# A change to a kernel

A Trainium2 kernel in raw Bass. Each change is traced through the code before it is run; then its result is given, and at the end why.

## The inputs

From the reference program:

~~~python
kernel_name = 'mk_vit_tower_d1_tok_img256_r4_719273'
~~~

The reference program's inputs, by name, type and shape:

~~~text
x: float32 [64, 1, 84, 84]
L0_tok_W: float32 [7, 64]
L0_tok_b: float32 [64]
L0_attn_Q: float32 [8, 32, 64]
L0_attn_K: float32 [8, 32, 64]
L0_attn_VO: float32 [8, 64, 64]
L0_ffn_gamma: float32 [64]
L0_ffn_beta: float32 [64]
L0_ffn_Wr: float32 [64, 8]
L0_ffn_br: float32 [8]
L0_ffn_W1: float32 [8, 64, 128]
L0_ffn_b1: float32 [8, 128]
L0_ffn_W2: float32 [8, 128, 64]
L0_ffn_b2: float32 [8, 64]
~~~

## The kernel

This version passes the check below. Parts that the changes do not touch are left out, as marked.

~~~python
import concourse.bass as bass
from concourse import mybir
from contextlib import ExitStack
F32 = mybir.dt.float32
F32R = mybir.dt.float32r
BF16 = mybir.dt.bfloat16
ALU = mybir.AluOpType
ACT = mybir.ActivationFunctionType
AX = mybir.AxisListType
IMGS, PX, T, D = 64, 84, 64, 64
GRID = 8
HEADS, R = 8, 32
EXPERTS, HID = 8, 128
HALVES, PAIRS = 2, 16
NPAIR = HALVES * PAIRS
GP = 4
GCOL = GP * 2 * T
NG = NPAIR // GP
TOK = IMGS * T
MAPS = 7
FROWS = 64
QCOL = 512
NQ = TOK // (2 * QCOL)
EPS = 1e-5
BIG = -3.0e38
MAGIC = 0x5F3759DF
I32 = mybir.dt.int32
BUSY = (3, 10, 9, 9)
X_BANKS = (0, 1, 2, 3, 5, 6, 7, 5)
def vit_block(nc, x, tok_w, tok_b, wq, wk, wvo, gamma, beta, wr, br, w1, b1, w2, b2,
              ops_c, square_c, pick_c, out):
    ctx = ExitStack()
    with ctx:
        def sb(name, shape, dt=F32):
            return ctx.enter_context(nc.sbuf_tensor(name, shape, dt))
        def sem(name):
            return ctx.enter_context(nc.semaphore(name))
# ... lines 38 to 70 left out
        xT = sb("xT", [128, TOK], F32R)
        xfT = sb("xfT", [128, TOK], F32R)
        mean = sb("mean", [128, 8 * NQ])
        var = sb("var", [128, 8 * NQ])
# ... lines 75 to 90 left out
        rs = sb("rs", [128, 2, HEADS])
        oT = sb("oT", [128, NPAIR * T])
        w1_s = sb("w1_s", [128, EXPERTS * HID])
        w1a = sb("w1a", [128, EXPERTS * HID], F32R)
        w1b = sb("w1b", [128, EXPERTS * HID], F32R)
        b1_s = sb("b1_s", [HID, EXPERTS])
        b1f = sb("b1f", [HID, EXPERTS])
        w2_s = sb("w2_s", [HID, EXPERTS, D])
        b2_s = sb("b2_s", [24, D])
        b2r = sb("b2r", [24, D])
        b2p = sb("b2p", [24, 3, D], BF16)
        wr_s = sb("wr_s", [128, EXPERTS])
        wrab = sb("wrab", [128, 2 * EXPERTS], F32R)
        br_s = sb("br_s", [128, EXPERTS])
        brf = sb("brf", [128, EXPERTS])
        lg = sb("lg", [128, 16, EXPERTS])
        lg2 = sb("lg2", [128, 16, EXPERTS])
        oh1 = sb("oh1", [128, 16, EXPERTS])
        oh2 = sb("oh2", [128, 16, EXPERTS])
        ca = sb("ca", [128, 16, EXPERTS])
        top1 = sb("top1", [128, 16])
        top2 = sb("top2", [128, 16])
        at = sb("at", [128, 16])
        lead = sb("lead", [128, 2, 16])
        g1 = sb("g1", [128, 16])
        g2 = sb("g2", [128, 16])
        gp = sb("gp", [128, 16, 3, EXPERTS], BF16)
        gT = sb("gT", [24, TOK], BF16)
        gTs = sb("gTs", [24, 2 * QCOL], BF16)
        banks = ctx.enter_context(nc.psum_tensor("banks", [128, 8, 512], F32))
        ps = [banks[:, b, :] for b in range(8)]
        VPB, TB, OB, SIDE = ps[4], ps[5], ps[6], ps[7]
        YB = ps[6]
        ld_x = [sem(f"ld_x{c}") for c in range(4)]
        ld_row, ld_con, ld_tok, ld_att, ld_ffn, ld_ffp = (sem(n) for n in ("ld_row", "ld_con", "ld_tok", "ld_att", "ld_ffn", "ld_ffp"))
        busy_sb = sem("busy_sb")
        zeroed, consts, wtok_sb, wprep, bias_mm, bias_sb = (sem(n) for n in ("zeroed", "consts", "wtok_sb", "wprep", "bias_mm", "bias_sb"))
        t0_mm, t0_act, t0_dve, t1_mm, t1_act, t1_dve = (sem(n) for n in ("t0_mm", "t0_act", "t0_dve", "t1_mm", "t1_act", "t1_dve"))
        ft_mm, ft_sb, mean_mm, h_mm, h_sb = (sem(n) for n in ("ft_mm", "ft_sb", "mean_mm", "h_mm", "h_sb"))
        qk_mm, qk_half, qk_sb = sem("qk_mm"), sem("qk_half"), sem("qk_sb")
        dve_step = sem("dve_step")
        centred, squared, normed, part1, part2 = (sem(n) for n in ("centred", "squared", "normed", "part1", "part2"))
        xt_mm, xt_act, xt_dve = sem("xt_mm"), sem("xt_act"), sem("xt_dve")
        x_mm, x_sb, prep_mm, prep_sb = sem("x_mm"), sem("x_sb"), sem("prep_mm"), sem("prep_sb")
        s_mm, mx_done, s_sub, e_done, sm_done, r_done, p_norm = (sem(n) for n in (
            "s_mm", "mx_done", "s_sub", "e_done", "sm_done", "r_done", "p_norm"))
        t_mm, t_sb, v_mm, v_sb, o_mm, o_sb = (sem(n) for n in ("t_mm", "t_sb", "v_mm", "v_sb", "o_mm", "o_sb"))
        side_mm, side_free = sem("side_mm"), sem("side_free")
        join_mm, join_sb, mean_sb, lg_sb, pool_step = (sem(n) for n in ("join_mm", "join_sb", "mean_sb", "lg_sb", "pool_step"))
        rstd_sb, gates_mm, gates_sb = sem("rstd_sb"), sem("gates_mm"), sem("gates_sb")
        lead_v, lead_t, gate_sp = sem("lead_v"), sem("lead_t"), sem("gate_sp")
        gts_sb, u_mm, g_mm, hid_sb, hw_sb, y_mm, y_sb, yt_mm, h_out, stored = (sem(n) for n in (
            "gts_sb", "u_mm", "g_mm", "hid_sb", "hw_sb", "y_mm", "y_sb", "yt_mm", "h_out", "stored"))
        block = ctx.enter_context(nc.Block())
        def halfs(t, f):
            return t[:, 2 * f:2 * f + 2].rearrange("p k a j e -> p (k a j) e")
        def centre(engine, f):
            c = slice(16 * f, 16 * f + 16)
            return engine.tensor_tensor(halfs(xc, f), halfs(h, f), mean[:, c].unsqueeze(2).to_broadcast([128, 16, D]), ALU.subtract)
        def apply(engine, f):
            c = slice(16 * f, 16 * f + 16)
            return engine.tensor_tensor(halfs(sq, f), halfs(xc, f), rstd[:, c].unsqueeze(2).to_broadcast([128, 16, D]), ALU.mult)
        def second_part(engine, f):
            c = slice(16 * f, 16 * f + 16)
            return engine.tensor_tensor(x12[:, c, 1, :], halfs(sq, f), x12[:, c, 0, :], ALU.subtract)
        def gates(engine, link, f):
            up = lambda ap: ap.unsqueeze(2).to_broadcast([128, 16, EXPERTS])
            engine.wait_ge(lead_t, f + 1)
            engine.tensor_scalar(g1[:, :], lead[:, 1, :], 0.5, 0.5, ALU.mult, ALU.add)
            link(engine.tensor_scalar(g2[:, :], lead[:, 1, :], -0.5, 0.5, ALU.mult, ALU.add))
            engine.tensor_tensor(oh1[:, :, :], oh1[:, :, :], up(g1[:, :]), ALU.mult)
            link(engine.tensor_tensor(oh2[:, :, :], oh2[:, :, :], up(g2[:, :]), ALU.mult))
            link(engine.tensor_tensor(oh1[:, :, :], oh1[:, :, :], oh2[:, :, :], ALU.add))
        def gate_parts(engine, link):
            link(engine.tensor_copy(gp[:, :, 0, :], oh1[:, :, :]))
            link(engine.tensor_tensor(oh2[:, :, :], oh1[:, :, :], gp[:, :, 0, :], ALU.subtract))
            link(engine.tensor_copy(gp[:, :, 1, :], oh2[:, :, :]))
            engine.tensor_tensor(gp[:, :, 2, :], oh2[:, :, :], gp[:, :, 1, :], ALU.subtract).then_inc(gate_sp, 1)
        def attention(slot, side):
            with slot.engine.Fori(0, NG // 4) as i:
                for q in range(2):
                    for p in range(GP):
                        slot(i * 2 + q, q, p, i * (2 * GP) + (q * GP + p), 2)
            for g in range(NG // 2, NG):
                for p in range(GP):
                    slot(g, g % 2, p, g * GP + p, min(2, NG - 1 - g))
                    side(0, (g - NG // 2) * GP + p)
        def feed_forward(step, side, before_loop=lambda: None):
            for k in range(NQ // 2):
                step(k, lambda n: side(1, 8 * k + n))
            before_loop()
            with step.engine.Fori(NQ // 2, NQ) as k:
                step(k, lambda n: None)
        def on(engine):
            def mark(f):
                f.engine = engine
                return f
            return mark
# ... lines 189 to 206 left out
        def _(pool):
# ... lines 208 to 222 left out
            steps = [0]
            def link(ins):
                steps[0] += 1
                ins.then_inc(pool_step, 1)
                pool.wait_ge(pool_step, steps[0])
            pool.wait_ge(ld_ffn, 16 * 4)
            pool.tensor_copy(pick[:, :, :], pick_f[:, :, :]).then_inc(wprep, 1)
            pool.wait_ge(ld_ffp, 16 * 11)
            link(pool.tensor_copy(b2p[:, 0, :], b2_s[:, :]))
            link(pool.tensor_tensor(b2r[:, :], b2_s[:, :], b2p[:, 0, :], ALU.subtract))
            link(pool.tensor_copy(b2p[:, 1, :], b2r[:, :]))
            pool.tensor_tensor(b2p[:, 2, :], b2r[:, :], b2p[:, 1, :], ALU.subtract).then_inc(wprep, 1)
            pool.wait_ge(mean_sb, 1)
            pool.wait_ge(h_sb, 2)
            centre(pool, 1).then_inc(centred, 1)
            def norm(n, b):
                pool.wait_ge(r_done, n + 1)
                pool.tensor_tensor(
                    pn[:, b, :].rearrange("p (q o u) -> p o q u", o=2, u=T),
                    ex[:, b, :].rearrange("p (o q u) -> p o q u", o=2, u=T),
                    rs[:, b, :].rearrange("p (o q) -> p o q", o=2).unsqueeze(3).to_broadcast([128, 2, 4, T]),
                    ALU.mult).then_inc(p_norm, 1)
            norm(0, 0)
            @on(pool)
            def slot(g, gb, p, n, left):
                if p < GP - 1 or left >= 1:
                    norm(n + 1, (p + 1) % 2)
# ... lines 250 to 259 left out
        def _(act):
# ... lines 261 to 267 left out
            for c in (1, 3):
                act.wait_ge(t0_mm, c + 1)
                act.activation(t0[:, 4 * c:4 * c + 4, :].rearrange("p m w -> p (m w)"), ps[c][:, 0:4 * PX], ACT.Copy).then_inc(t0_act, 1)
            for c in (1, 3):
                act.wait_ge(t1_mm, c + 1)
                act.activation(t1[:, :, 4 * c:4 * c + 4, :].rearrange("w r m i -> w m r i"),
                               ps[4 + c][0:PX, :].rearrange("w (m r i) -> w m r i", m=4, i=GRID), ACT.Copy).then_inc(t1_act, 1)
            def residual(f):
                for a in range(2):
                    act.wait_ge(h_mm, 2 * f + a + 1)
                    if f == 0:
                        act.wait_ge(centred, a + 1)
                    act.activation(h[:, 2 * f:2 * f + 2, a, :, :], ps[2 + 2 * f + a][:, :].rearrange("p (q j e) -> p q j e", q=2, e=D),
                                   ACT.Copy).then_inc(h_sb, 1)
            def squares(f, count):
                act.wait_ge(centred, count)
                act.activation(halfs(sq, f), halfs(xc, f), ACT.Square).then_inc(squared, 1)
            def first_part(f, count):
                act.wait_ge(normed, count)
                act.activation(x12[:, 16 * f:16 * f + 16, 0, :].bitcast(F32R), halfs(sq, f), ACT.Copy).then_inc(part1, 1)
            def xt_out(c):
                act.wait_ge(xt_mm, c + 1)
                f, q, a = c // 4, (c // 2) % 2, c % 2
                act.activation(
                    xT[:, :].rearrange("p (f m a j i) -> p f a j m i", f=2, m=PAIRS, a=2, i=GRID)[:, f, a, 4 * q:4 * q + 4],
                    ps[X_BANKS[c]][:, :].rearrange("p (j m i) -> p j m i", j=4, i=GRID), ACT.Copy).then_inc(xt_act, 1)
            squares(0, 2)
            residual(1)
            residual(0)
            act.wait_ge(qk_mm, 1)
            act.activation(qk1[:, :], ps[6][:, :], ACT.Copy, scale=1.0 / 8.0).then_inc(qk_half, 1)
            squares(1, 3)
            first_part(0, 1)
            xt_out(1)
            xt_out(3)
            def x_twice(g, gb):
                act.wait_ge(x_mm, g + 1)
                act.activation(xd[:, gb, :], SIDE[:, :], ACT.Copy).then_inc(x_sb, 1)
            def prep(k, gb, q, bank=VPB):
                act.wait_ge(prep_mm, k + 1)
                act.activation(gq[:, gb, q, :], bank[:, :], ACT.Copy).then_inc(prep_sb, 1)
            def exps(n, b):
                act.wait_ge(s_sub, n + 1)
                act.activation(ex[:, b, :], sc[:, b, :], ACT.Exp).then_inc(e_done, 1)
            def values(n, b):
                act.wait_ge(v_mm, n + 1)
                act.activation(vv[:, b].rearrange("p a q e -> p (a q e)"), VPB[:, :], ACT.Copy).then_inc(v_sb, 1)
            x_twice(0, 0)
            for k in range(6):
# ... lines 317 to 325 left out
            def slot(g, gb, p, n, left):
                act.wait_ge(t_mm, n + 1)
                act.activation(pT[:, p % 2, :], TB[:, :], ACT.Copy).then_inc(t_sb, 1)
                if p == 0 and left >= 1:
                    x_twice(g + 1, 1 - gb)
                if p < GP - 1 or left >= 1:
                    values(n + 1, (p + 1) % 2)
                if isinstance(n, int):
                    between(0, n - NPAIR // 2)
                if p < 2 and left >= 1:
                    prep(n + 6, 1 - gb, p + 2)
                if p >= 2 and left >= 2:
                    prep(n + 6, gb, p - 2)
                if p < 2 or left >= 1:
                    exps(n + 2, p % 2)
                if p == GP - 1:
                    act.wait_ge(o_mm, g + 1)
                    act.activation(
                        oT[:, :].rearrange("p (j c) -> p j c", j=GRID)[:, :, bass.ds(g * (GP * GRID), GP * GRID)].rearrange("p j (m i) -> p j m i", i=GRID),
                        OB[:, 0:GP * T].rearrange("p (m j i) -> p j m i", m=GP, j=GRID), ACT.Copy).then_inc(o_sb, 1)
            def input_out(f, c):
                act.wait_ge(side_mm, 6 * f + 1 + c)
                act.activation(xfT[:, f * 2048 + c * 512:f * 2048 + c * 512 + 512], SIDE[:, :], ACT.Copy).then_inc(side_free, 1)
            def lead_out(f):
                act.wait_ge(lead_v, f + 1)
                act.activation(lead[:, 1, :], lead[:, 0, :], ACT.Tanh, scale=0.5).then_inc(lead_t, 1)
            def gates_out(f):
                act.wait_ge(side_mm, 6 * f + 6)
                act.activation(gT[:, f * 2048:f * 2048 + 1024], SIDE[0:24, :].bitcast(BF16), ACT.Copy).then_inc(side_free, 1)
            def side(f, step):
                if step == (2, 1)[f]:
                    squares(f, 4 + f)
                if f == 1 and step == 5:
                    first_part(1, 4)
                first = (6, 7)[f]
                if first <= step < first + 4:
                    input_out(f, step - first)
                if f == 1 and step == 13:
                    lead_out(1)
                if f == 0 and step == 14:
                    gates_out(0)
                if f == 0 and step == 15:
                    units(0, 0)
                if f == 1 and step == 15:
                    gates_out(1)
            def between(f, step):
                if step == 5:
                    first_part(0, 3)
                if step == 13:
                    lead_out(0)
            def units(k, n):
                for a in range(2):
                    b = 2 * (n % 2) + a
                    act.wait_ge(u_mm, k * 16 + (2 * n + a + 1))
                    act.activation(hid[:, b, :], ps[b][:, :], ACT.Gelu, bias=b1f[:, n:n + 1]).then_inc(hid_sb, 1)
            attention(slot, side)
            @on(act)
            def step(k, side):
                for n in range(EXPERTS):
                    if n or not (isinstance(k, int) and k == 0):
                        units(k, n)
                    side(n)
                act.wait_ge(y_mm, k * 8 + 8)
                act.activation(yT[:, :], YB[:, :], ACT.Copy).then_inc(y_sb, 1)
            feed_forward(step, side)
        @block.vector
        def _(dve):
            steps = [0]
            def link(ins):
                steps[0] += 1
                ins.then_inc(dve_step, 1)
                dve.wait_ge(dve_step, steps[0])
            def rsqrt(y, v, half_v, t, first, last):
                if first == 0:
                    dve.tensor_scalar(half_v, v, -0.5, None, ALU.mult)
                    link(dve.tensor_scalar(y.bitcast(I32), v.bitcast(I32), 1, None, ALU.logical_shift_right))
                    link(dve.tensor_scalar(y.bitcast(I32), y.bitcast(I32), -1.0, float(MAGIC), ALU.mult, ALU.add))
                for _ in range(first, last):
                    link(dve.tensor_tensor(t, y, y, ALU.mult))
                    link(dve.tensor_tensor(t, t, half_v, ALU.mult))
                    link(dve.scalar_tensor_tensor(y, t, 1.5, y, op0=ALU.add, op1=ALU.mult))
            def weights(part):
                if part == 0:
                    dve.wait_ge(ld_ffn, 16 * 4)
                    dve.wait_ge(ld_ffp, 16 * 11)
                    link(dve.tensor_scalar(w1a[:, :], w1_s[:, :], gam[:, :], None, ALU.mult))
                    dve.scalar_tensor_tensor(w1b[:, :], w1_s[:, :], gam[:, :], w1a[:, :].bitcast(F32),
                                             op0=ALU.mult, op1=ALU.subtract).then_inc(wprep, 1)
                if part == 1:
                    link(dve.tensor_scalar(wrab[:, 0:EXPERTS], wr_s[:, :], gam[:, :], None, ALU.mult))
                    dve.scalar_tensor_tensor(wrab[:, EXPERTS:2 * EXPERTS], wr_s[:, :], gam[:, :], wrab[:, 0:EXPERTS].bitcast(F32),
                                             op0=ALU.mult, op1=ALU.subtract).then_inc(wprep, 1)
                if part == 2:
                    dve.wait_ge(bias_mm, 1)
                    dve.tensor_tensor(b1f[:, :], b1_s[:, :], ps[7][:, 128:136], ALU.add).then_inc(bias_sb, 1)
                    dve.tensor_tensor(brf[:, :], br_s[:, :], ps[7][:, 136:144], ALU.add).then_inc(bias_sb, 1)
            dve.memset(busy[:, :], 1.0).then_inc(busy_sb, 1)
            dve.wait_ge(ld_con, 16)
            dve.tensor_copy(identb[:, :], ident[:, :]).then_inc(consts, 1)
            dve.tensor_copy(fold[:, :], fold_f[:, :]).then_inc(consts, 1)
            dve.wait_ge(ld_tok, 64)
            link(dve.reduce_sum(wavg[:, :], wrep[:, :], axis=AX.X))
            link(dve.tensor_scalar(wavg[:, :], wavg[:, :], 1.0 / D, None, ALU.mult))
            dve.tensor_scalar(wmean[:, :], mask[:, :], wavg[:, :], None, ALU.mult).then_inc(wtok_sb, 1)
            dve.tensor_tensor(wtok[:, :, :], wrep[:, :].unsqueeze(1).to_broadcast([128, GRID, D]),
                              mask[:, :].unsqueeze(2).to_broadcast([128, GRID, D]), ALU.mult).then_inc(wtok_sb, 1)
            for c in (0, 2):
                dve.wait_ge(t0_mm, c + 1)
                dve.tensor_copy(t0[:, 4 * c:4 * c + 4, :].rearrange("p m w -> p (m w)"), ps[c][:, 0:4 * PX]).then_inc(t0_dve, 1)
            for c in (0, 2):
# ... lines 436 to 446 left out
            for a in range(2):
                    dve.wait_ge(h_mm, a + 1)
                    for q in range(2):
                        k = q
                        ins = dve.tensor_tensor(
                            xc[:, k, a, :, :], ps[2 + a][:, 256 * q:256 * q + 256].rearrange("p (j e) -> p j e", j=4),
                            mean[:, 8 * k + 4 * a:8 * k + 4 * a + 4].unsqueeze(2).to_broadcast([128, 4, D]), ALU.subtract)
                    ins.then_inc(centred, 1)
            def scale(f, count, one_eps, eps):
                c = slice(16 * f, 16 * f + 16)
                dve.wait_ge(squared, count)
                link(dve.reduce_sum(var[:, c], halfs(sq, f), axis=AX.X))
                link(dve.tensor_scalar(var[:, c], var[:, c], one_eps / D, eps, ALU.mult, ALU.add))
            def newton(f, first=0, last=3):
                c = slice(16 * f, 16 * f + 16)
                rsqrt(rstd[:, c], var[:, c], hvar[:, c], tmp[:, c], first, last)
            def xt_out(c):
                dve.wait_ge(xt_mm, c + 1)
                f, q, a = c // 4, (c // 2) % 2, c % 2
                dve.tensor_copy(
                    xT[:, :].rearrange("p (f m a j i) -> p f a j m i", f=2, m=PAIRS, a=2, i=GRID)[:, f, a, 4 * q:4 * q + 4],
                    ps[X_BANKS[c]][:, :].rearrange("p (j m i) -> p j m i", j=4, i=GRID)).then_inc(xt_dve, 1)
# ... lines 469 to 475 left out
            dve.scalar_tensor_tensor(qk2[:, :], ps[6][:, :], 1.0 / 8.0, qk1[:, :].bitcast(F32),
                                     op0=ALU.mult, op1=ALU.subtract).then_inc(qk_sb, 1)
            xt_out(0)
            xt_out(2)
            weights(2)
            newton(1)
            apply(dve, 1).then_inc(normed, 1)
            def less_max(n, b):
                dve.wait_ge(s_mm, n + 1)
                raw = banks[:, 2 * b:2 * b + 2, 0:256].rearrange("p o (q u) -> p o q u", u=T)
                peak = mx[:, b, :].rearrange("p (o q) -> p o q", o=2)
                dve.reduce_max(peak, raw, axis=AX.X).then_inc(mx_done, 1)
                dve.wait_ge(mx_done, n + 1)
                dve.tensor_tensor(sc[:, b, :].rearrange("p (o q u) -> p o q u", o=2, u=T), raw,
                                  peak.unsqueeze(3).to_broadcast([128, 2, 4, T]), ALU.subtract).then_inc(s_sub, 1)
            def sums(n, b):
                dve.wait_ge(e_done, n + 1)
                dve.reduce_sum(sm[:, b, :], ex[:, b, :].rearrange("p (h u) -> p h u", u=T), axis=AX.X).then_inc(sm_done, 1)
                dve.wait_ge(sm_done, n + 1)
                dve.reciprocal(rs[:, b, :], sm[:, b, :]).then_inc(r_done, 1)
# ... lines 496 to 503 left out
            def slot(g, gb, p, n, left):
                if p < GP - 1 or left >= 1:
                    sums(n + 1, (p + 1) % 2)
                if isinstance(n, int):
                    between(n - NPAIR // 2)
                if p < 2 or left >= 1:
                    less_max(n + 2, p % 2)
            def largest(src, onehot, top):
                link(dve.reduce_max(top[:, :], src[:, :, :], axis=AX.X))
                link(dve.tensor_tensor(onehot[:, :, :], src[:, :, :], top[:, :].unsqueeze(2).to_broadcast([128, 16, EXPERTS]), ALU.is_equal))
            def first_of(onehot):
                link(dve.tensor_tensor(ca[:, :, :], onehot[:, :, :], rev[:, :].unsqueeze(1).to_broadcast([128, 16, EXPERTS]), ALU.mult))
                link(dve.reduce_max(at[:, :], ca[:, :, :], axis=AX.X))
                link(dve.tensor_tensor(onehot[:, :, :], ca[:, :, :], at[:, :].unsqueeze(2).to_broadcast([128, 16, EXPERTS]), ALU.is_equal))
            def join(f, q):
                k = 2 * f + q
                bank = SIDE if f == 0 else ps[4 + q]
                dve.wait_ge(join_mm, k + 1)
                hk = h[:, k].rearrange("p a j e -> p j a e")
                dve.tensor_tensor(hk, hk, bank[:, :].rearrange("p (j a e) -> p j a e", j=4, e=D), ALU.add).then_inc(join_sb, 1)
            def means(f):
                c = slice(16 * f, 16 * f + 16)
                dve.wait_ge(join_sb, 2 * f + 2)
                link(dve.reduce_sum(mean[:, c], halfs(h, f), axis=AX.X))
                dve.tensor_scalar(mean[:, c], mean[:, c], 1.0 / D, None, ALU.mult).then_inc(mean_sb, 1)
            def gates_out(f):
                dve.wait_ge(gates_mm, f + 1)
                dve.tensor_copy(gT[:, f * 2048 + 1024:f * 2048 + 2048], (YB, SIDE)[f][0:24, :].bitcast(BF16)).then_inc(gates_sb, 1)
            def variance(f):
                scale(f, 3 + f, 1.0 + EPS, EPS * EPS)
            def top_one(f):
                dve.wait_ge(side_mm, 6 * f + 5)
                E3 = [128, 16, EXPERTS]
                two = SIDE[:, 0:256].rearrange("p (s c n) -> p s c n", c=2, n=EXPERTS)
                link(dve.tensor_tensor(lg[:, :, :], two[:, :, 0, :], brf[:, :].unsqueeze(1).to_broadcast(E3), ALU.add))
                dve.tensor_tensor(lg[:, :, :], lg[:, :, :], two[:, :, 1, :], ALU.add).then_inc(lg_sb, 1)
                dve.wait_ge(lg_sb, f + 1)
                largest(lg, oh1, top1)
            def top_two():
                link(dve.scalar_tensor_tensor(lg2[:, :, :], oh1[:, :, :], BIG, lg[:, :, :], op0=ALU.mult, op1=ALU.add))
                largest(lg2, oh2, top2)
            def lead_of():
                first_of(oh2)
                dve.tensor_tensor(lead[:, 0, :], top1[:, :], top2[:, :], ALU.subtract).then_inc(lead_v, 1)
            def between(step):
                if step == 1:
                    join(0, 1)
                if step == 2:
                    dve.wait_ge(mean_sb, 2)
                    centre(dve, 0).then_inc(centred, 1)
                if step == 3:
                    variance(0)
# ... lines 556 to 558 left out
                    top_one(0)
                if step == 12:
                    top_two()
                if step == 14:
                    gate_parts(dve, link)
            def side(f, step):
                if f == 0:
                    if step == 0:
                        join(0, 0)
                    if step == 1:
                        means(0)
                    if step == 3:
                        newton(0, 0, 1)
                    if step == 4:
                        apply(dve, 0).then_inc(normed, 1)
                    if step == 5:
                        dve.wait_ge(part1, 3)
                        second_part(dve, 0).then_inc(part2, 1)
                    if step in (7, 8):
                        weights(step - 7)
                    if step == 11:
                        first_of(oh1)
                    if step == 12:
                        lead_of()
                    if step == 13:
                        gates(dve, link, 0)
                else:
                    if step == 1:
                        variance(1)
                    if step == 2:
                        newton(1, 0, 1)
                    if step == 3:
                        newton(1, 1, 3)
                        dve.sem_inc(rstd_sb, 1)
                    if step == 11:
                        top_one(1)
                        first_of(oh1)
                    if step == 12:
                        top_two()
                        lead_of()
            attention(slot, side)
            def result(k, done):
                dve.wait_ge(yt_mm, done)
                hk = h[:, :, :, :, :].rearrange("p k a j e -> p (k a j e)")[:, bass.ds(k * 512, 512)].rearrange(
                    "p (a j e) -> p j a e", a=2, e=D)
                dve.tensor_tensor(hk, hk, ps[7][:, :].rearrange("p (j a e) -> p j a e", j=4, e=D), ALU.add).then_inc(h_out, 1)
            def stage(k):
                dve.tensor_copy(gTs[:, :], gT[:, bass.ds(k * (2 * QCOL), 2 * QCOL)]).then_inc(gts_sb, 1)
            dve.wait_ge(side_free, 5)
            stage(0)
            join(1, 0)
# ... lines 610 to 613 left out
            def step(k, side):
                if not (isinstance(k, int) and k == 0):
                    dve.wait_ge(y_mm, k * 8)
                    if isinstance(k, int):
                        dve.wait_ge(gates_sb, 1)
                    stage(k)
                for n in range(EXPERTS):
                    for a in range(2):
# ... lines 622 to 624 left out
                        if n >= 2:
                            dve.wait_ge(y_mm, k * 8 + (n - 1))
                        dve.tensor_tensor(hw[:, b, :], hid[:, b, :], ps[4 + a][:, :], ALU.mult).then_inc(hw_sb, 1)
                    if n == 0 and not (isinstance(k, int) and k == 0):
                        result(k - 1, k)
                    side(n)
            def second_gates():
                gates_out(1)
                dve.wait_ge(side_free, 10)
                dve.wait_ge(gates_sb, 2)
            feed_forward(step, side, second_gates)
            result(NQ - 1, NQ)
        @block.tensor
        def _(pe):
            def keep_busy(count, bank=ps[7]):
                for _ in range(count):
                    pe.matmul(bank[:, :], busy[:, :], busy[:, :].unsqueeze(1).to_broadcast([128, 4, 128]), start=True, stop=True)
            pe.wait_ge(busy_sb, 1)
            pe.wait_ge(ld_row, 16)
            for c in range(4):
# ... lines 645 to 667 left out
            for m in range(4):
                f, a = m // 2, m % 2
                last = pe.matmul(ps[6 * f][:, 8 * a:8 * a + 8], feat[64 * f:64 * f + 64, 128 * a:128 * a + 128],
                                 wmean[64 * f:64 * f + 64, :], start=True, stop=True)
            last.then_inc(mean_mm, 1)
            for m in range(4):
                f, a = m // 2, m % 2
                pe.matmul(ps[2 + m][:, :], feat[64 * f:64 * f + 64, 128 * a:128 * a + 128],
                          wtok[64 * f:64 * f + 64, :, :].rearrange("k j e -> k (j e)"), start=True, stop=True).then_inc(h_mm, 1)
            pe.wait_ge(ld_att, 80)
            pe.wait_ge(mean_sb, 1)
            for hd in range(HEADS):
                last = pe.matmul(ps[6][:, hd * D:(hd + 1) * D], k_s[:, hd, :, :], q_s[:, hd, :], start=True, stop=True)
            last.then_inc(qk_mm, 1)
            keep_busy(BUSY[1])
            pe.wait_ge(ld_ffn, 16 * 4)
            pe.wait_ge(ld_ffp, 16 * 11)
            for n in range(EXPERTS):
                pe.matmul(ps[7][:, 128 + n:129 + n], w1_s[0:D, n * HID:(n + 1) * HID], bet[0:D, :], start=True, stop=True)
            pe.matmul(ps[7][:, 136:144], bet[0:D, :].to_broadcast([D, 128]), wr_s[0:D, :], start=True, stop=True).then_inc(bias_mm, 1)
            def x_turned(c):
                bank = ps[X_BANKS[c]]
                for j in range(4):
                    last = pe.transpose(bank[:, 128 * j:128 * j + 128], x12[:, 4 * c + j, :, :].rearrange("p a e -> p (a e)"), ident[:, :])
                last.then_inc(xt_mm, 1)
            pe.wait_ge(h_sb, 4)
# ... lines 694 to 700 left out
            def x_twice(g):
                pe.matmul(SIDE[:, :], fold[:, :], xT[:, bass.ds(g * GCOL, GCOL)], start=True, stop=True).then_inc(x_mm, 1)
            def prep(g, q, bank=VPB):
                cols = xT[:, bass.ds(g * GCOL, GCOL)]
                w = slice(128 * q, 128 * q + 128)
                pe.matmul(bank[:, :], qk1[:, w], cols, start=True, stop=False)
                pe.matmul(bank[:, :], qk2[:, w], cols, start=False, stop=True).then_inc(prep_mm, 1)
            def scores(n, gb, p, b):
                for o, a in ((0, 0), (1, 1), (1, 0), (0, 1)):
                    t0 = 128 * p + 64 * a
                    last = pe.matmul(banks[64 * a:64 * a + 64, 2 * b + o, 0:256], xd[64 * o:64 * o + 64, gb, t0:t0 + 64],
                                     gq[64 * o:64 * o + 64, gb, :, t0:t0 + 64], start=True, stop=True)
                last.then_inc(s_mm, 1)
            def values(n, gb, p):
                for a in range(2):
                    for o in range(2):
                        t0 = 128 * p + 64 * a
                        last = pe.matmul(VPB[64 * o:64 * o + 64, 256 * a:256 * a + 256], xd[64 * o:64 * o + 64, gb, t0:t0 + 64],
                                         vo[64 * o:64 * o + 64, :, :].rearrange("p q e -> p (q e)"), start=True, stop=True)
                last.then_inc(v_mm, 1)
            pe.wait_ge(bias_sb, 2)
# ... lines 722 to 742 left out
            def slot(g, gb, p, n, left):
                total = NPAIR
                if isinstance(n, int):
                    pe.wait_ge(prep_sb, min(n + 6, total))
                else:
                    pe.wait_ge(prep_sb, n + 6)
                if p == 2 and left >= 1:
                    pe.wait_ge(x_sb, g + 2)
                pe.wait_ge(v_sb, n + 1)
# ... lines 752 to 754 left out
                last.then_inc(t_mm, 1)
                if isinstance(n, int) and n == NPAIR // 2 + 1:
                    outputs(0, 1)
                if p == 0 and left >= 1:
                    if isinstance(n, int) and n > NPAIR // 2:
                        pe.wait_ge(join_sb, 2)
                        if n - NPAIR // 2 == 8:
                            pe.wait_ge(side_free, 2)
                    x_twice(g + 1)
                if p < GP - 1:
                    values(n + 1, gb, p + 1)
                elif left >= 1:
                    values(n + 1, 1 - gb, 0)
                if p < 2:
                    scores(n + 2, gb, p + 2, p % 2)
                elif left >= 1:
                    scores(n + 2, 1 - gb, p - 2, p % 2)
                if (p < 2 and left >= 1) or left >= 2:
                    pe.wait_ge(v_sb, n + 2)
                    prep(g + 1 if p < 2 else g + 2, (p + 2) % 4)
                pe.wait_ge(t_sb, n + 1)
                for q in range(4):
                    for a in range(2):
                        last = pe.matmul(OB[64 * a:64 * a + 64, T * p:T * p + T], vv[:, p % 2, a, q, :],
                                         pT[:, p % 2, 128 * q + 64 * a:128 * q + 64 * a + 64], start=q == 0, stop=q == 3)
                if p == GP - 1:
                    last.then_inc(o_mm, 1)
            def outputs(f, q):
                if f == 0 and q == 0:
                    pe.wait_ge(x_sb, NG // 2 + 2)
                if q == 0:
                    pe.wait_ge(o_sb, 4 * f + 4)
                if f == 0 and q == 1:
                    pe.wait_ge(join_sb, 1)
                bank = SIDE if f == 0 else ps[4 + q]
                for j in range(4):
                    c = 256 * (4 * q + j) + 128 * f
                    last = pe.transpose(bank[:, 128 * j:128 * j + 128], oT[:, c:c + 128], ident[:, :])
                last.then_inc(join_mm, 1)
            def gates_turned(f, c):
                bank = YB if f == 0 and c == 1 else SIDE
                if c == 0:
                    pe.wait_ge(gate_sp, f + 1)
                    pe.wait_ge(lg_sb, f + 1)
                elif f == 1:
                    pe.wait_ge(side_free, 10)
                for s in range(8):
                    last = pe.transpose(bank[0:24, :].bitcast(BF16)[:, 128 * s:128 * s + 128],
                                        gp[:, 8 * c + s, :, :].rearrange("p c n -> p (c n)"), identb[:, :])
                last.then_inc((side_mm, gates_mm)[c], 1)
            def input_turned(f, c):
                if c == 0:
                    pe.wait_ge(part2, 3 + f)
                if f == 0 and c == 2:
                    pe.wait_ge(x_sb, NG)
                if f == 1 and c == 2:
                    pe.wait_ge(h_out, 1)
                if 5 * f + c:
                    pe.wait_ge(side_free, 5 * f + c)
                for j in range(4):
                    last = pe.transpose(SIDE[:, 128 * j:128 * j + 128],
                                        x12[:, 16 * f + 4 * c + j, :, :].rearrange("p a e -> p (a e)"), ident[:, :])
                last.then_inc(side_mm, 1)
            def logits(f):
                if f == 0:
                    pe.wait_ge(wprep, 4)
                pe.wait_ge(side_free, 5 * f + 4)
                for s in range(16):
                    t = f * 2048 + 128 * s
                    last = pe.matmul(SIDE[:, 16 * s:16 * s + 16], xfT[:, t:t + 128], wrab[:, :], start=True, stop=True)
                last.then_inc(side_mm, 1)
            def hidden(k, n):
                for a in range(2):
                    b = 2 * (n % 2) + a
                    if n >= 2:
                        pe.wait_ge(hid_sb, k * 16 + (2 * (n - 2) + a + 1))
                    cols = xfT[:, bass.ds(k * (2 * QCOL) + a * QCOL, QCOL)]
                    pe.matmul(ps[b][:, :], w1a[:, n * HID:(n + 1) * HID], cols, start=True, stop=False)
                    pe.matmul(ps[b][:, :], w1b[:, n * HID:(n + 1) * HID], cols, start=False, stop=True).then_inc(u_mm, 1)
            def side(f, step):
                if f == 0 and step == 0:
                    outputs(0, 0)
                if 6 <= step < 10:
                    input_turned(f, step - 6)
                if step == 10:
                    logits(f)
                if f == 0 and step == 14:
                    gates_turned(0, 0)
                if f == 0 and step >= 14:
                    hidden(0, step - 14)
                if f == 1 and step == 14:
                    gates_turned(1, 0)
            attention(slot, side)
            @on(pe)
            def step(k, side):
                def spread(n):
                    for a in range(2):
                        if n >= 1:
                            pe.wait_ge(hw_sb, k * 16 + (2 * (n - 1) + a + 1))
                        pe.matmul(ps[4 + a][:, :], pick[:, n, :], gTs[:, a * QCOL:(a + 1) * QCOL], start=True, stop=True).then_inc(g_mm, 1)
                first = isinstance(k, int) and k == 0
                if not first:
                    hidden(k, 0)
                pe.wait_ge(gts_sb, k + 1)
                if first:
                    pe.wait_ge(join_sb, 4)
                spread(0)
                if first:
                    pe.wait_ge(gates_sb, 1)
                else:
                    hidden(k, 1)
                    turned(k)
# ... lines 867 to 881 left out
            def turned(done):
                pe.wait_ge(y_sb, done)
                if isinstance(done, int) and done == 1:
                    pe.wait_ge(side_free, 7)
                for j in range(4):
                    last = pe.transpose(ps[7][:, 128 * j:128 * j + 128], yT[:, 128 * j:128 * j + 128], ident[:, :])
                last.then_inc(yt_mm, 1)
# ... lines 889 to 893 left out
def _half_size(n):
    import numpy as np
    lo, hi = np.zeros((n // 2, n)), np.zeros((n // 2, n))
    for i in range(n // 2):
        lo[i, 2 * i] = lo[i, 2 * i + 1] = hi[i, 2 * i] = 0.7071067811865476
        hi[i, 2 * i + 1] = -0.7071067811865476
    return lo, hi
def _resize(n, m):
    import numpy as np
    at = (np.arange(m) + 0.5) * n / m - 0.5
    w = np.maximum(0.0, 1.0 - np.abs(at[:, None] - np.arange(n)[None]) * m / n)
    return w / w.sum(1, keepdims=True)
def _constants():
    import numpy as np
# ... lines 908 to 920 left out
    rev = np.tile(EXPERTS - np.arange(EXPERTS), (128, 1))
    fold = np.tile(np.eye(D), (2, 2))
    mask, one = np.zeros((2, FROWS, GRID)), np.zeros((2, FROWS, 1))
    mask[:, :MAPS * GRID] = np.tile(np.eye(GRID), (MAPS, 1))
# ... lines 925 to 931 left out
_INS = ['x', 'L0_tok_W', 'L0_tok_b', 'L0_attn_Q', 'L0_attn_K', 'L0_attn_VO', 'L0_ffn_gamma', 'L0_ffn_beta', 'L0_ffn_Wr',
        'L0_ffn_br', 'L0_ffn_W1', 'L0_ffn_b1', 'L0_ffn_W2', 'L0_ffn_b2']
_CONST = ['ops', 'square', 'pick']
def kernel(**inputs):
# ... lines 936 to 942 left out
    for name, a in given:
        arrays[f"in_{name}_dram"] = a
        args.append(nc.dram_tensor(f"in_{name}_dram", a.shape, _mybir.dt.from_np(a.dtype), kind="ExternalInput").ap())
    args.append(nc.dram_tensor("out_dram", (IMGS, T, D), _mybir.dt.float32, kind="ExternalOutput").ap())
# ... lines 947 to 950 left out
~~~

## The check

Each version is built for the chip and then run in the instruction-level simulator with its race detector on. The run must end, and the outputs must be finite and agree with the reference within bounds. A version can fail by a data race, a semaphore race, a deadlock, NaN or inf, wrong values, a read of memory that it has not written, or a refusal by the build. The simulator fills memory that was never written with NaN and refuses most reads of bytes that still belong to an earlier tile.

## Change 1, to the kernel above

~~~diff
--- before.py
+++ after.py
@@ -108,6 +108,7 @@
         oh1 = sb("oh1", [128, 16, EXPERTS])
         oh2 = sb("oh2", [128, 16, EXPERTS])
         ca = sb("ca", [128, 16, EXPERTS])
+        lp = sb("lp", [128, 256])
         top1 = sb("top1", [128, 16])
         top2 = sb("top2", [128, 16])
         at = sb("at", [128, 16])
@@ -123,7 +124,7 @@
         YB = ps[6]
         ld_x = [sem(f"ld_x{c}") for c in range(4)]
         ld_row, ld_con, ld_tok, ld_att, ld_ffn, ld_ffp = (sem(n) for n in ("ld_row", "ld_con", "ld_tok", "ld_att", "ld_ffn", "ld_ffp"))
-        busy_sb = sem("busy_sb")
+        busy_sb, wr_sb, lp_mm, lp_sb = sem("busy_sb"), sem("wr_sb"), sem("lp_mm"), sem("lp_sb")
         zeroed, consts, wtok_sb, wprep, bias_mm, bias_sb = (sem(n) for n in ("zeroed", "consts", "wtok_sb", "wprep", "bias_mm", "bias_sb"))
         t0_mm, t0_act, t0_dve, t1_mm, t1_act, t1_dve = (sem(n) for n in ("t0_mm", "t0_act", "t0_dve", "t1_mm", "t1_act", "t1_dve"))
         ft_mm, ft_sb, mean_mm, h_mm, h_sb = (sem(n) for n in ("ft_mm", "ft_sb", "mean_mm", "h_mm", "h_sb"))
@@ -344,13 +345,13 @@
                         oT[:, :].rearrange("p (j c) -> p j c", j=GRID)[:, :, bass.ds(g * (GP * GRID), GP * GRID)].rearrange("p j (m i) -> p j m i", i=GRID),
                         OB[:, 0:GP * T].rearrange("p (m j i) -> p j m i", m=GP, j=GRID), ACT.Copy).then_inc(o_sb, 1)
             def input_out(f, c):
-                act.wait_ge(side_mm, 6 * f + 1 + c)
+                act.wait_ge(side_mm, 5 * f + 1 + c)
                 act.activation(xfT[:, f * 2048 + c * 512:f * 2048 + c * 512 + 512], SIDE[:, :], ACT.Copy).then_inc(side_free, 1)
             def lead_out(f):
                 act.wait_ge(lead_v, f + 1)
                 act.activation(lead[:, 1, :], lead[:, 0, :], ACT.Tanh, scale=0.5).then_inc(lead_t, 1)
             def gates_out(f):
-                act.wait_ge(side_mm, 6 * f + 6)
+                act.wait_ge(side_mm, 6 * f + 5)
                 act.activation(gT[:, f * 2048:f * 2048 + 1024], SIDE[0:24, :].bitcast(BF16), ACT.Copy).then_inc(side_free, 1)
             def side(f, step):
                 if step == (2, 1)[f]:
@@ -360,6 +361,9 @@
                 first = (6, 7)[f]
                 if first <= step < first + 4:
                     input_out(f, step - first)
+                if f == 0 and step == 10:
+                    act.wait_ge(lp_mm, 1)
+                    act.activation(lp[:, :], OB[:, 256:512], ACT.Copy).then_inc(lp_sb, 1)
                 if f == 1 and step == 13:
                     lead_out(1)
                 if f == 0 and step == 14:
@@ -414,7 +418,7 @@
                 if part == 1:
                     link(dve.tensor_scalar(wrab[:, 0:EXPERTS], wr_s[:, :], gam[:, :], None, ALU.mult))
                     dve.scalar_tensor_tensor(wrab[:, EXPERTS:2 * EXPERTS], wr_s[:, :], gam[:, :], wrab[:, 0:EXPERTS].bitcast(F32),
-                                             op0=ALU.mult, op1=ALU.subtract).then_inc(wprep, 1)
+                                             op0=ALU.mult, op1=ALU.subtract).then_inc(wr_sb, 1)
                 if part == 2:
                     dve.wait_ge(bias_mm, 1)
                     dve.tensor_tensor(b1f[:, :], b1_s[:, :], ps[7][:, 128:136], ALU.add).then_inc(bias_sb, 1)
@@ -532,9 +536,12 @@
             def variance(f):
                 scale(f, 3 + f, 1.0 + EPS, EPS * EPS)
             def top_one(f):
-                dve.wait_ge(side_mm, 6 * f + 5)
+                if f == 0:
+                    dve.wait_ge(lp_sb, 1)
+                else:
+                    dve.wait_ge(side_mm, 5 + 5)
                 E3 = [128, 16, EXPERTS]
-                two = SIDE[:, 0:256].rearrange("p (s c n) -> p s c n", c=2, n=EXPERTS)
+                two = (lp[:, :], SIDE[:, 0:256])[f].rearrange("p (s c n) -> p s c n", c=2, n=EXPERTS)
                 link(dve.tensor_tensor(lg[:, :, :], two[:, :, 0, :], brf[:, :].unsqueeze(1).to_broadcast(E3), ALU.add))
                 dve.tensor_tensor(lg[:, :, :], lg[:, :, :], two[:, :, 1, :], ALU.add).then_inc(lg_sb, 1)
                 dve.wait_ge(lg_sb, f + 1)
@@ -574,8 +581,8 @@
                     if step == 5:
                         dve.wait_ge(part1, 3)
                         second_part(dve, 0).then_inc(part2, 1)
-                    if step in (7, 8):
-                        weights(step - 7)
+                    if step in (6, 7):
+                        weights(7 - step)
                     if step == 11:
                         first_of(oh1)
                     if step == 12:
@@ -772,6 +779,9 @@
                 if (p < 2 and left >= 1) or left >= 2:
                     pe.wait_ge(v_sb, n + 2)
                     prep(g + 1 if p < 2 else g + 2, (p + 2) % 4)
+                if isinstance(n, int) and 7 <= n - NPAIR // 2 < 11:
+                    c = n - NPAIR // 2 - 7
+                    logits(0, 4 * c, 4 * c + 4)
                 pe.wait_ge(t_sb, n + 1)
                 for q in range(4):
                     for a in range(2):
@@ -779,6 +789,8 @@
                                          pT[:, p % 2, 128 * q + 64 * a:128 * q + 64 * a + 64], start=q == 0, stop=q == 3)
                 if p == GP - 1:
                     last.then_inc(o_mm, 1)
+                if isinstance(n, int) and n - NPAIR // 2 == 10:
+                    last.then_inc(lp_mm, 1)
             def outputs(f, q):
                 if f == 0 and q == 0:
                     pe.wait_ge(x_sb, NG // 2 + 2)
@@ -815,14 +827,17 @@
                     last = pe.transpose(SIDE[:, 128 * j:128 * j + 128],
                                         x12[:, 16 * f + 4 * c + j, :, :].rearrange("p a e -> p (a e)"), ident[:, :])
                 last.then_inc(side_mm, 1)
-            def logits(f):
-                if f == 0:
-                    pe.wait_ge(wprep, 4)
-                pe.wait_ge(side_free, 5 * f + 4)
-                for s in range(16):
+            def logits(f, first, last):
+                bank = OB[:, 256:512] if f == 0 else SIDE[:, 0:256]
+                if first == 0:
+                    pe.wait_ge(wr_sb, 1)
+                for s in range(first, last):
+                    if s % 4 == 0:
+                        pe.wait_ge(side_free, (4 + f) * f + s // 4 + 1)
                     t = f * 2048 + 128 * s
-                    last = pe.matmul(SIDE[:, 16 * s:16 * s + 16], xfT[:, t:t + 128], wrab[:, :], start=True, stop=True)
-                last.then_inc(side_mm, 1)
+                    ins = pe.matmul(bank[:, 16 * s:16 * s + 16], xfT[:, t:t + 128], wrab[:, :], start=True, stop=True)
+                if f == 1:
+                    ins.then_inc(side_mm, 1)
             def hidden(k, n):
                 for a in range(2):
                     b = 2 * (n % 2) + a
@@ -836,10 +851,12 @@
                     outputs(0, 0)
                 if 6 <= step < 10:
                     input_turned(f, step - 6)
-                if step == 10:
-                    logits(f)
+                if f == 1 and step == 10:
+                    logits(1, 0, 16)
                 if f == 0 and step == 14:
                     gates_turned(0, 0)
+                if f == 0 and step == 14:
+                    pe.wait_ge(wprep, 3)
                 if f == 0 and step >= 14:
                     hidden(0, step - 14)
                 if f == 1 and step == 14:
~~~

### Trace

1. Hunks in order.
- SBUF gains `lp` [128, 256] F32, and semaphores `wr_sb`, `lp_mm`, `lp_sb` appear.
- ACT `input_out` waits `side_mm` at 5f+1+c; `gates_out` waits 6f+5.
- ACT `side(0, 10)` copies `OB[:, 256:512]` (bank 6) into `lp`.
- DVE `weights(1)` increments `wr_sb` instead of `wprep`.
- `top_one` reads `lp` for f=0 and SIDE (bank 7) for f=1, waiting on `lp_sb` or on `side_mm` 10.
- The two `weights` parts swap and come at steps 6 and 7.
- The PE `slot` issues four logits matmuls per slot at n=23..26, and `lp_mm` rides on the last OB matmul of n=26.
- `logits` takes a range, with new `side_free` waits.
- PE `side` calls `logits(1, 0, 16)` and waits for `wprep` 3 at step 14.

2. Does `side_mm` still add up? For f=0, four `input_turned` give 1..4 and gates give 5. For f=1, inputs give 6..9, logits 10 and gates 11. `input_out(1, c)` waits 6..9, `gates_out` waits 5 and 11, and `top_one(1)` waits 10. All match.

3. `side_free` gives 1..4 from inputs, 5 from gates, then 6..9 and 10. `lp` does not add to it. `input_turned` still waits 5f+c, and `pe.wait_ge(side_free, 10)` still names the second gates copy.

4. `wprep` now comes from `pick`, `b2p` and `w1b`: total 3. The PE waits for 3 before `hidden(0, 0)`. DVE computes `w1b` at step 7 and `wrab` at step 6. The first logits wait `wr_sb` 1, so the producer of each weight precedes its reader.

5. Can the moved f=0 logits deadlock? n=23 needs `side_free` 1, from ACT side step 6 after ACT slot 22; its transposes were issued by PE side step 6. n=24 needs 2, n=25 needs 3, n=26 needs 4, each from the previous side step. For n=25, ACT slot 24 needs `v_mm` 26, `prep_mm` 31 and `x_mm` 8, all issued by PE slot 24 before this point; scores(26) is there too. For n=24, ACT slot 23 needs `o_mm` 6, which PE slot 23 supplies. No printed wait closes a cycle.

6. Do those matmuls meet an ACT read of bank 6? At n=24 (g=6, p=0) the PE writes columns 320:384 before `pe.wait_ge(t_sb, n + 1)`, while ACT may still copy `OB[:, 0:256]` of g=5. The preceding branch has p<2 and left=1, so `pe.wait_ge(v_sb, n + 2)` requires 26. ACT issues values(25) in slot 24, behind the slot 23 OB copy, on a queue the Trainium skill describes as strict FIFO for ScalarE. That wait protects the bank as the `t_sb` wait would: both rest on a later ACT instruction's increment.

7. Does `start=True` in bank 6 break accumulation? The Trainium skill's PSUM page says the first matmul's flag clears written-bits over the whole bank in the quadrants touched. The logits stand before the `for q in range(4)` group of their slot and after the previous slot's group has finished. No partial sum is open, and the finished data stays.

8. The `lp` read: ACT waits `lp_mm` 1, carried by the final OB matmul at n=26. Matmuls complete in program order, so all sixteen logits are covered. The next bank 6 write is the OB group at n=27, after `t_sb` 28; ACT issues that copy behind the `lp` copy. DVE reads `lp` after `lp_sb`. The step number of `top_one(0)` is in an omitted part; the full [128, 256] is written by then in any case.

9. Gates of f=0 write SIDE at step 14. The last SIDE reader is `input_out(0, 3)`, and n=26 logits already waited `side_free` 4. This is covered.

10. Now f=1. The removed line was `pe.wait_ge(side_free, 5 * f + 4)`, which gave 9 before any logits. The new one is `(4 + f) * f + s // 4 + 1`: s=0 gives 6, s=4 gives 7, s=8 gives 8, s=12 gives 9. Here the destination is `SIDE[:, 0:256]`, the same bank that the transposes fill, unlike f=0. `input_turned(1, 3)` at step 9 itself waits for 8, overwrites all of SIDE, and raises `side_mm` to 9. `logits(1, 0, 16)` follows at step 10. Waits 6, 7 and 8 are therefore already met, and matmuls s=0..11 write columns 0:192 without a value of 9.

11. Who reads SIDE then? `input_out(1, 3)` waits `side_mm` 9, copies `SIDE[:, :]` and only at completion makes `side_free` 9. Nothing in the `logits` waits puts s=0..11 after that read. Sixteen matmuls are issued at once, so only s=12..15 are held.

12. Could another PE wait order it? Some lines of the PE `step` are left out. ACT performs `input_out(1, 3)` at side step 10, which is k=1, n=2, after `units(1, 2)`. An ordering through `hid_sb` would need a value from `units(1, 3)`, namely 23 or more. `hidden(1, 4)` asks for 21 and 22, which come before the ACT copy. `spread(3)` asks for hw of n=2, which depends on the same hid values. PE prefetch by printed code is two experts: hidden 0 and 1 precede the loop. `turned(1)` asks only for `y_sb` 1 and `side_free` 7 and sits before step 8. No printed wait supplies the order.

13. Effect: TensorE writes and ScalarE reads bank 7 in the same quadrants with no order. Columns 0:192 of the last `xfT` chunk may also take logits instead of normalised input. The detector needs only the unordered accesses.

14. Ranking: the f=0 move holds at its riskiest place by the `v_sb` 26 wait. The f=1 logits lost their guard of 9 on the first twelve matmuls. A data race on SIDE between `logits(1, ...)` and `input_out(1, 3)` is the forecast; wrong values would be its consequence. The omitted PE lines leave a small doubt.

Verdict before the run: it fails with a data race (chance of passing: 5 in 100).

### Result

The version failed with a data race.

~~~text
PsumBankConflict: PSUM bank conflict (core 0): Activation READ(banks) and the earlier PE WRITE(banks) both use PSUM bank 7, partitions 0-31, and nothing orders them: the earlier instruction is PE instruction #1055 and engine Activation is only synchronized with PE instructions through #1038.
Prior Instruction I-2636 :  PE Matmult wait:S[side_free]>=8 out=[dt.float32@banks_set+3712:[[4096, 128], [1, 16]]] in=[dt.float32r@wrab_set:[[16, 128], [1, 16]], dt.float32r@xfT_set+3072:[[4096, 128], [1, 128]]] start_tensor_calc=True stop_tensor_calc=True tile_size=(128, 128) tile_position=(0, 0) 
Current Instruction I-597 : ACT Activation wait:S[side_mm]>=9 out=[dt.float32r@xfT_set+3584:[[4096, 128], [1, 512]]] in=[dt.float32@banks_set+3584:[[4096, 128], [1, 512]], 0, 1, 0] func=ActivationFunctionType.Copy  update:S[side_free]++1
~~~

## Trying a fix

Steps 10 to 13 found this fault. PE #1055, I-2636, waits `side_free` 8 and starts 128 words into bank 7 (3712 against 3584), so it is s=8. The reader, ACT I-597, is `input_out(1, 3)` on `side_mm` 9; its increment makes 9. The first matmul needs that count.

~~~diff
--- before.py
+++ after.py
@@ -834,5 +834,5 @@
                 for s in range(first, last):
                     if s % 4 == 0:
-                        pe.wait_ge(side_free, (4 + f) * f + s // 4 + 1)
+                        pe.wait_ge(side_free, 9 if f == 1 else s // 4 + 1)
                     t = f * 2048 + 128 * s
                     ins = pe.matmul(bank[:, 16 * s:16 * s + 16], xfT[:, t:t + 128], wrab[:, :], start=True, stop=True)
~~~

For f=1 the matmul s=0 and all after it now follow the ACT copy of `SIDE[:, :]`, as under the removed `5 * f + 4`. For f=0 the waits stay 1 to 4, so the matmuls spread over four slots remain. The copy needs `side_mm` 9, raised before the logits, so no new cycle is seen. The small risk is a left-out line that still counts the old `side_mm` or `wprep` values. Chance of passing: 92 in 100.

The patched version passed the check.

The run confirms the cure in the simulator; the patched version was not run on a chip. For f=1 every matmul now waits for `side_free` 9, and the f=0 waits stay at 1 to 4. Only the staggered f=1 waits of the change are given up; at s=4, 8 and 12 the wait for 9 repeats one already met.

## Why change 1 failed

The deciding rule is in the message and in the Trainium skill's PSUM page: two engines on one bank and quadrant need an order. Before the change, `pe.wait_ge(side_free, 5 * f + 4)` gave that order ahead of the whole loop. By that page a TensorE write that overlaps a ScalarE read raises `PSUM_COLLISION` and the read mostly gets wrong data, so a run on a chip could fail too if they overlap (not run).

The trace in hindsight. The forecast was right, by the right cause. Steps 10 and 11 decided it. Step 12 rested partly on left-out lines of the PE `step`; the result settles that they supply no order. The wrong values of step 13 were not reached by the run. The bank 6 argument of steps 6 to 8 also fits the patched version, which keeps the f=0 waits at 1 to 4 and passed.

To carry over. When one wait before a loop of matmuls is split into rising waits per chunk, check it against the readers of the destination bank as well as the producers of the input: the first write into a shared PSUM bank must be ordered after its last reader in the same quadrants, by that reader's signal or by another wait that implies it, as `v_sb` 26 does for bank 6.
